# A change to a kernel

A Trainium2 kernel in raw Bass. Each change is traced through the code before it is run; then its result is given, and at the end why.

## The inputs

From the reference program:

~~~python
kernel_name = 'mk_recurrent_d2_jaxref_r8_99eb28'
~~~

The reference program's inputs, by name, type and shape:

~~~text
L0_attn_x: float32 [1, 2048, 128]
L0_attn_w_qkv: float32 [128, 384]
L0_attn_w_out: float32 [128, 128]
L0_attn_b_out: float32 [128]
L0_attn_gamma: float32 [128]
L0_attn_beta: float32 [128]
L0_ffn_attention_mask: float32 [4, 1, 512, 512]
L0_ffn_position_ids: int32 [4, 512]
L0_ffn_router_w: float32 [128, 1]
L0_ffn_router_b: float32 [1]
L0_ffn_wq: float32 [128, 128]
L0_ffn_wk: float32 [128, 128]
L0_ffn_wv: float32 [128, 128]
L0_ffn_wo: float32 [128, 128]
L0_ffn_w1: float32 [128, 512]
L0_ffn_w2: float32 [512, 128]
L0_ffn_ln1: float32 [128]
L0_ffn_ln2: float32 [128]
L1_attn_W_Q: float32 [16, 128, 64]
L1_attn_W_K: float32 [16, 128, 64]
L1_attn_W_V: float32 [16, 128, 64]
L1_attn_W_O: float32 [16, 64, 128]
L1_attn_b_Q: float32 [16, 64]
L1_attn_b_K: float32 [16, 64]
L1_attn_b_V: float32 [16, 64]
L1_attn_b_O: float32 [128]
L1_ffn_w_gate: int32 [384, 128]
L1_ffn_w_up: int32 [384, 128]
L1_ffn_w_down: int32 [128, 384]
~~~

## The kernel

This version passes the check below. Parts that the changes do not touch are left out, as marked.

~~~python
from contextlib import ExitStack
import math
import numpy as np
import concourse.bass as bass
from concourse import mybir
F32 = mybir.dt.float32
F32R = mybir.dt.float32r
BF16 = mybir.dt.bfloat16
I32 = mybir.dt.int32
ALU = mybir.AluOpType
ACT = mybir.ActivationFunctionType
AX_X = mybir.AxisListType.X
P = 128
S = 2048
D = 128
T = S // P
C = 512
NC = S // C
TC = C // P
H = 16
# ... lines 21 to 30 left out
SEL = S // 8 - 1
SLOTS = SEL + 1
NS = SLOTS // P
SELS = [P, SEL - P]
# ... lines 35 to 42 left out
NEG = -1e30
EXP_MAX = 80.0
class Chain:
    def __init__(self, engine, semaphore):
        self.engine, self.semaphore, self.steps = engine, semaphore, 0
    def __call__(self, instruction):
        instruction.then_inc(self.semaphore, 1)
        self.steps += 1
        self.engine.wait_ge(self.semaphore, self.steps)
def rsqrt_refine(link, nc, out, root, square, work):
    link(nc.vector.reciprocal(out, root))
    link(nc.vector.tensor_tensor(work, out, out, ALU.mult))
    link(nc.vector.tensor_tensor(work, work, square, ALU.mult))
    link(nc.vector.tensor_scalar(work, work, -0.5, 1.5, ALU.mult, ALU.add))
    link(nc.vector.tensor_tensor(out, out, work, ALU.mult))
class Shared:
    pass
def prepare(nc, a, sh):
    with ExitStack() as ctx:
        def sb(name, shape, dt=F32):
            return ctx.enter_context(nc.sbuf_tensor(name, shape, dt))
        def sem(name):
            return ctx.enter_context(nc.semaphore(name))
        wqkv = sb("wqkv", [P, 3 * D])
        w_parts = sb("w_parts", [P, 3, D])
        stats = sb("stats", [P, T, 6])
        moments = sb("moments", [P, T, 2])
        var_eps = sb("var_eps", [P, T])
        root = sb("root", [P, T])
# ... lines 72 to 83 stand in the diff
        ident_zero = sem("ident_zero")
        ident_done = sem("ident_done")
        var_done = sem("var_done")
        root_done = sem("root_done")
        norm_step = sem("norm_step")
        normed = sem("normed")
        turned = sem("turned")
        turned_out = sem("turned_out")
        projected = sem("projected")
        high_done = sem("high_done")
        low_done = sem("low_done")
        v_projected = sem("v_projected")
# ... lines 96 to 106 stand in the diff
            for c in range(NC):
# ... lines 108 to 115 stand in the diff
            sp.dma_start(pos_last[:, :], pos_dram[MP - 1:MP].partition_broadcast(P)).then_inc(router_loaded, 16)
            for m in range(2):
                for n in range(PARTS):
                    sp.wait_ge([high_done, low_done][n], NC * (m + 1))
                    to = sh.q_dram[:, n, :] if m == 0 else sh.k_dram[:, n, :, :]
                    sp.dma_start(to, parts[:, m, n, :].bitcast(F32)).then_inc(parts_stored, 16)
            sp.wait_ge(parts_stored, 16 * 2 * PARTS)
        @block.gpsimd
        def _(pool):
            nc.gpsimd.memset(sh.ident[:, :], 0.0).then_inc(ident_zero, 1)
            nc.gpsimd.memset(sh.ones[:, :], 1.0).then_inc(cs_done, 1)
            pool.wait_ge(ident_zero, 1)
            nc.gpsimd.affine_select(out=sh.ident[:, :], in_=sh.ident[:, :], compare_op=ALU.not_equal, fill=1.0,
                                    base=0, pattern=[[-1, P]], channel_multiplier=1).then_inc(ident_done, 1)
            pool.wait_ge(w_loaded, 16)
            for m in range(3):
# ... lines 132 to 137 stand in the diff
            for t in range(T):
                if t % TC == 0:
                    dve.wait_ge(x_loaded[t // TC], 16)
                stat = nc.vector.bn_stats(stats[:, t, :], sh.x[:, t, :])
# ... lines 142 to 145 left out
            nc.vector.tensor_scalar(var_eps[:, :], moments[:, :, 1], LN_EPS, None, ALU.add).then_inc(var_done, 1)
            dve.wait_ge(root_done, 1)
            rsqrt_refine(link, nc, rstd[:, :], root[:, :], var_eps[:, :], newton[:, :])
            for t in range(T):
                nc.vector.tensor_scalar(sh.xa[:, t, 0:D], sh.x[:, t, :], moments[:, t, 0:1], rstd[:, t:t + 1],
                                        ALU.subtract, ALU.mult).then_inc(normed, 1)
            dve.wait_ge(router_loaded, 64)
# ... lines 153 to 174 stand in the diff
            nc.scalar.activation(root[:, :], var_eps[:, :], ACT.Sqrt).then_inc(root_done, 1)
# ... lines 176 to 186 stand in the diff
            for t in range(T):
                pe.wait_ge(normed, t + 1)
                last = nc.tensor.transpose(bank[t // TC][:, (t % TC) * P:(t % TC + 1) * P], sh.xa[:, t, 0:D],
                                           sh.ident[:, :])
                if t % TC == TC - 1:
                    last.then_inc(turned, 1)
            pe.wait_ge(w_parted, 3)
# ... lines 194 to 211 stand in the diff
        q_parts = sh.q_dram[head].rearrange("j n s -> (j n) s")
        queue.dma_start(q_rows[h * ROWS0:(h + 1) * ROWS0, :].bitcast(F32),
                        q_parts.unsqueeze(0).to_broadcast([PARTS, PARTS * HD0, S])).then_inc(loaded, 16)
    k_parts = sh.k_dram[group * GH:(group + 1) * GH].rearrange("h n j s -> (h n j) s")
    queue.dma_start(k_rows[:, :].bitcast(F32),
                    k_parts.unsqueeze(1).to_broadcast([GH * PARTS * HD0, PARTS, S])).then_inc(loaded, 16)
def join_moments(nc, sh, src, t0, tiles):
    for t in range(t0, t0 + tiles):
        last = nc.vector.bn_stats(sh.stats[:, t, :], src[:, t, 0:D])
    return last
def join_variance(nc, link, sh, n, at, var_done):
    for t in range(at.start, at.stop):
        last = nc.vector.bn_aggr(sh.moments[:, n, t, :], sh.stats[:, t, :])
    link(last)
    nc.vector.tensor_scalar(sh.var_eps[:, n, at], sh.moments[:, n, at, 1], LN_EPS, None, ALU.add).then_inc(var_done, 1)
def join_refine(nc, link, sh, n, at, scaled):
    rsqrt_refine(link, nc, sh.rstd[:, n, at], sh.root[:, n, at], sh.var_eps[:, n, at], sh.newton[:, at])
    return nc.vector.scalar_tensor_tensor(out=sh.shift[:, n, at], in0=sh.moments[:, n, at, 0], scalar=-1.0,
                                          in1=sh.rstd[:, n, at], op0=ALU.mult, op1=ALU.mult).then_inc(scaled, 1)
def join_result(nc, link, sh, c, x_done):
    at = slice(c * TC, (c + 1) * TC)
    for t in range(c * TC, (c + 1) * TC):
        last = nc.gpsimd.tensor_scalar(sh.xa[:, t, 0:D], sh.xa[:, t, 0:D], sh.rstd[:, 0, t:t + 1],
                                       sh.shift[:, 0, t:t + 1], ALU.mult, ALU.add)
    link(last)
    link(nc.gpsimd.tensor_tensor(sh.xa[:, at, 0:D], sh.xa[:, at, 0:D], sh.g[:, at, :], ALU.mult))
    nc.gpsimd.tensor_tensor(sh.x[:, at, :], sh.x[:, at, :], sh.xa[:, at, 0:D], ALU.add).then_inc(x_done, 1)
def join_normal(nc, sh, c, normed):
    for t in range(c * TC, (c + 1) * TC):
        last = nc.gpsimd.tensor_scalar(sh.xa[:, t, 0:D], sh.x[:, t, :], sh.rstd[:, 1, t:t + 1],
                                       sh.shift[:, 1, t:t + 1], ALU.mult, ALU.add)
    last.then_inc(normed, 1)
def join_sum(nc, sh, c, mixed):
    at = slice(c * TC, (c + 1) * TC)
    return nc.vector.tensor_tensor(sh.xa[:, at, 0:D], mixed.rearrange("p (t d) -> p t d", d=D), sh.xa[:, at, 0:D], ALU.add)
def divide_turn(nc, dve, sh, turn, out_bank, den_step, steps, out_done):
# ... lines 248 to 250 left out
    nc.vector.tensor_scalar(sh.den[:, :, :], view[:, :, :, HD0], KERN_EPS * math.sqrt(HD0), None, ALU.add)\
# ... lines 252 to 255 left out
    nc.vector.tensor_tensor(heads.rearrange("p t (h j) -> p t h j", j=HD0), view[:, :, :, 0:HD0],
                            sh.den[:, :, :].unsqueeze(3).to_broadcast([P, TC, GH, HD0]), ALU.mult).then_inc(out_done, 1)
def attention0(nc, a, sh):
    with ExitStack() as ctx:
        def sb(name, shape, dt=F32):
            return ctx.enter_context(nc.sbuf_tensor(name, shape, dt))
        def sem(name):
            return ctx.enter_context(nc.semaphore(name))
# ... lines 264 to 296 left out
        normed = sem("o0_normed")
        bank = sh.bank
# ... lines 299 to 307 left out
        SPARE = [s for s in range(STEPS)
                 if s % T == DIVIDE and s >= T or s in AFTER and AFTER[s][1] in DVE_FULL or s < G * T and s % T == 12]
        ON_ACT = [2 * s + 1 for s in SPARE]
# ... lines 311 to 316 left out
        def _(sp):
            load_rows(sp, sh, 2, q_rows[2], k_rows[2], rows_loaded[2])
            load_rows(sp, sh, 3, q_rows[3], k_rows[3], rows_loaded[3])
            sp.dma_start(sh.w_out[:, :], a["L0_attn_w_out"]).then_inc(sh.join_loaded, 16)
            for n, name in enumerate(("b_out", "gamma", "beta")):
                sp.dma_start(sh.rows[:, n, :], a["L0_attn_" + name].partition_broadcast(P)).then_inc(sh.join_loaded, 16)
# ... lines 323 to 325 left out
            sp.dma_start(sh.w_int[:, 2, :], a["L1_ffn_w_down"]).then_inc(sh.join_loaded, 16)
# ... lines 327 to 416 left out
        def _(act):
            def copy_out(turn):
# ... lines 419 to 421 left out
                nc.scalar.copy(sh.o_sb[:, :], out_bank[turn % 2]).then_inc(out_copied, 1)
            def copy_rows(c):
# ... lines 424 to 426 left out
                nc.scalar.copy(oT[:, :], out_bank[1]).then_inc(oT_done, 1)
# ... lines 428 to 450 left out
        def _(dve):
            link = Chain(dve, join_step)
            def join(c, after):
# ... lines 454 to 457 left out
                elif after in STATS:
                    part = STATS.index(after)
                    dve.wait_ge(summed, c + 1)
                    join_moments(nc, sh, sh.xa, c * TC + 2 * part, 2).then_inc(stats_done, 1)
# ... lines 462 to 477 left out
            for s in range(STEPS):
# ... lines 479 to 481 left out
                for m in range(2):
                    n = 2 * s + m
                    if n not in ON_ACT:
# ... lines 485 to 494 left out
def routed0(nc, a, sh):
    with ExitStack() as ctx:
        def sb(name, shape, dt=F32):
            return ctx.enter_context(nc.sbuf_tensor(name, shape, dt))
        def sem(name):
            return ctx.enter_context(nc.semaphore(name))
# ... lines 501 to 503 left out
        INV_FREQ = [float(f) for f in np.float32(1.0) / np.float32(10000.0) ** (
            np.arange(0, HD0, 2, dtype=np.float32) / np.float32(HD0))]
        mask = sb("mask", [P, MT, MP])
        w_att = sh.w_heads[:, 1, 0:H // 2, :].rearrange("p h d -> p (h d)").rearrange("p (m d) -> p m d", d=D)
# ... lines 508 to 520 stand in the diff
        onehot = sb("onehot", [P, T, SLOTS])
        onehotT = sb("onehotT", [P, NS, S])
        row_last = sb("row_last", [P, SLOTS])
        mask_cols = sh.w_heads[:, 2, :, :].rearrange("p h d -> p (h d)").rearrange("p (c s) -> p c s", s=SLOTS)
        mask_sel = sb("mask_sel", [P, NS, SLOTS])
# ... lines 526 to 532 left out
        newton = sb("newton_sel", [P, 2, NS])
        hn = sb("hn", [P, NS, D])
        hnT = sb("hnT", [P, SLOTS])
        rope = sb("rope", [P, 2, 2 * H, HALF])
        qk = sb("qk", [P, NS, 2 * H, 2, HALF])
# ... lines 538 to 548 stand in the diff
            .rearrange("p (n k q) -> p n k q", k=NS, q=SLOTS)
        RING = T * P // (NS * SLOTS)
        top = sb("top", [P, H, NS])
        total = sb("total", [P, NS, H])
        o = sb("o_sel", [P, NS, D])
        oT = sb("oT", [P, SLOTS])
        x1 = sb("x1_sel", [P, NS, D])
        gate = mask_cols[:, 0:FT, :].rearrange("p c s -> p (c s)")
        proc = sb("proc", [P, NS, D])
        mask_loaded = sem("mask_loaded")
        att_loaded = sem("att_loaded")
# ... lines 560 to 569 stand in the diff
        gathered = sem("gathered")
        tail_summed = sem("tail_summed")
        tails_added = sem("tails_added")
        clamped = sem("clamped")
        placed = sem("placed")
# ... lines 575 to 606 left out
        bank = sh.bank
        weight = sh.xa[:, :, D]
        mask_dram = a["L0_ffn_attention_mask"][0, 0]
        block = ctx.enter_context(nc.Block())
        @block.sync
        def _(sp):
            sp.dma_start(mask[:, :, :], mask_dram.rearrange("(t p) c -> p t c", p=P)).then_inc(mask_loaded, 16)
            for n, name in enumerate(("wq", "wk", "wv", "wo")):
                sp.dma_start(w_att[:, n, :], a["L0_ffn_" + name]).then_inc(att_loaded, 16)
            sp.dma_start(ln_b[:, 0, :], a["L0_ffn_ln1"].partition_broadcast(P)).then_inc(att_loaded, 16)
            sp.dma_start(ln_b[:, 1, :], a["L0_ffn_ln2"].partition_broadcast(P)).then_inc(att_loaded, 16)
            load_rows(sp, sh, 0, sh.q_rows[0], sh.k_rows[0], sh.rows_loaded[0])
            sp.dma_start(w1, a["L0_ffn_w1"]).then_inc(mlp_loaded, 16)
            sp.dma_start(w2, a["L0_ffn_w2"].rearrange("(t p) d -> p t d", p=P)).then_inc(mlp_loaded, 16)
            load_rows(sp, sh, 1, sh.q_rows[1], sh.k_rows[1], sh.rows_loaded[1])
# ... lines 622 to 637 stand in the diff
            nc.gpsimd.affine_select(out=head_rows[:, :], in_=head_rows[:, :], compare_op=ALU.is_ge, fill=0.0,
                                    base=HD0 - 1, pattern=[[HD0, H]], channel_multiplier=-1)\
                .then_inc(consts_set, 1)
            nc.gpsimd.memset(sh.v_cols[:, :, :, HD0 + 1:VW], 0.0)
            nc.gpsimd.memset(sh.v_cols[:, :, :, HD0:HD0 + 1], 1.0)
# ... lines 643 to 649 stand in the diff
            nc.gpsimd.tensor_tensor(tails[:, 0, :], tails[:, 0, :], tails[:, 2, :], ALU.add).then_inc(tails_added, 1)
# ... lines 651 to 676 stand in the diff
            nc.vector.scalar_tensor_tensor(out=keep[:, :], in0=rank[:, :], scalar=float(SEL), in1=weight,
                                           op0=ALU.is_equal, op1=ALU.mult, accum_out=thr_part[:, :])\
                .then_inc(thr_ready, 1)
            dve.wait_ge(gathered, 1)
            link(nc.vector.tensor_copy(xs[:, :, :], sh.psum[:, 4:4 + NS, 0:D + 2]))
            def rms_squares(n, src):
                for s in range(NS):
                    last = nc.vector.tensor_tensor_reduce(out=hn[:, s, :], in0=src[:, s, 0:D], in1=src[:, s, 0:D],
                                                          scale=1.0, scalar=0.0, op0=ALU.mult, op1=ALU.add,
                                                          accum_out=square[:, n, s:s + 1])
                link(last)
                nc.vector.tensor_scalar(square[:, n, :], square[:, n, :], 1.0 / D, RMS_EPS, ALU.mult, ALU.add)\
                    .then_inc(square_ready, 1)
            def rms_scale(n, src):
                dve.wait_ge(root_done, n + 1)
                rsqrt_refine(link, nc, rms[:, n, :], root[:, n, :], square[:, n, :], newton[:, n, :])
                for s in range(NS):
                    nc.vector.scalar_tensor_tensor(out=hn[:, s, :], in0=src[:, s, 0:D], scalar=rms[:, n, s:s + 1],
                                                   in1=ln_b[:, n, :], op0=ALU.mult, op1=ALU.mult)\
                        .then_inc(hn_done, 1)
# ... lines 697 to 702 stand in the diff
            link(last)
            dve.wait_ge(att_loaded, 96)
            rms_scale(0, xs)
            dve.wait_ge(tail_summed, 1)
            dve.wait_ge(thr_spread, 1)
            link(nc.vector.tensor_scalar(keep[:, :], weight, bank[7][:, 0:1], None, ALU.is_le))
            nc.vector.scalar_tensor_tensor(out=row_last[:, :], in0=bank[7][:, SLOTS:2 * SLOTS],
                                           scalar=sh.ident[:, P - 1:P], in1=onehot[:, MT - 1, :],
                                           op0=ALU.mult, op1=ALU.add).then_inc(clamped, 1)
            take_turned(0, bank[6])
            link(nc.vector.tensor_scalar(turns[:, :, :], angle[:, :, :], 1.0 / (2.0 * math.pi), ROUND,
                                         ALU.mult, ALU.add))
            link(nc.vector.tensor_scalar(turns[:, :, :], turns[:, :, :], ROUND, None, ALU.subtract))
            for part in TWO_PI:
                link(nc.vector.scalar_tensor_tensor(out=angle[:, :, :], in0=turns[:, :, :], scalar=-part,
                                                    in1=angle[:, :, :], op0=ALU.mult, op1=ALU.add))
            link(nc.vector.tensor_scalar(trig[:, :, 0, :], angle[:, :, :], math.pi / 2, None, ALU.add))
            link(nc.vector.tensor_scalar(turns[:, :, :], trig[:, :, 0, :], 3.1415925, None, ALU.is_gt))
            link(nc.vector.scalar_tensor_tensor(out=trig[:, :, 1, :], in0=turns[:, :, :], scalar=-2.0 * math.pi,
                                                in1=trig[:, :, 0, :], op0=ALU.mult, op1=ALU.add))
# ... lines 723 to 726 left out
            for s in range(NS):
                dve.wait_ge(qkv_done, s + 1)
                both = bank[4 + s][:, 0:2 * D].rearrange("p (h two j) -> p h two j", two=2, j=HALF)
                sine = trig[:, s, 0:1, :].to_broadcast([P, 2 * H, HALF])
                cosine = trig[:, s, 1:2, :].to_broadcast([P, 2 * H, HALF])
                for half, op in ((0, ALU.subtract), (1, ALU.add)):
                    nc.vector.tensor_tensor(rope[:, 0, :, :], both[:, :, half, :], cosine, ALU.mult)
                    link(nc.vector.tensor_tensor(rope[:, 1, :, :], both[:, :, 1 - half, :], sine, ALU.mult))
                    link(nc.vector.tensor_tensor(qk[:, s, :, half, :], rope[:, 0, :, :], rope[:, 1, :, :], op))
                nc.vector.tensor_copy(vs[:, s, :], bank[4 + s][:, 2 * D:3 * D]).then_inc(roped, 1)
            dve.wait_ge(qk_turned, 1)
            nc.vector.tensor_copy(kT[:, :], bank[6][:, SLOTS:2 * SLOTS])
            for h in range(H):
                if h == T - MT:
                    dve.wait_ge(mask_taken, 1)
                    link(nc.vector.tensor_copy(mask_sel[:, :, :], bank[7].rearrange("p (s k) -> p s k", s=NS)))
                nc.vector.tensor_scalar(qT[:, (h + MT) % T, :], bank[6][:, 0:SLOTS], head_rows[:, h:h + 1], None,
                                        ALU.mult).then_inc(qkT_done, 1)
            def mask_scores(h):
                dve.wait_ge(scored, h + 1)
                for s in range(NS):
                    last = nc.vector.tensor_tensor_reduce(
                        out=prob[:, h, s, :], in0=bank[h % 2][:, s * SLOTS:s * SLOTS + SEL],
                        in1=mask_sel[:, s, 0:SEL], scale=1.0, scalar=-3.0e38, op0=ALU.add, op1=ALU.max,
                        accum_out=top[:, h, s:s + 1])
                link(last)
                nc.vector.tensor_scalar(top[:, h, :], top[:, h, :], -1.0, None, ALU.mult).then_inc(masked, 1)
# ... lines 754 to 759 left out
            for h in range(H + 2):
                if h < H:
# ... lines 762 to 765 left out
            dve.wait_ge(weighted, H)
            nc.vector.tensor_tensor(o[:, :, :].rearrange("p s (h j) -> p s h j", j=HD0),
                                    bank[4][:, 0:NS * D].rearrange("p (s h j) -> p s h j", s=NS, j=HD0),
                                    total[:, :, :].unsqueeze(3).to_broadcast([P, NS, H, HD0]), ALU.mult)\
                .then_inc(o_done, 1)
            dve.wait_ge(o_turned, 1)
            nc.vector.tensor_copy(oT[:, :], bank[5][:, 0:SLOTS]).then_inc(oT_done, 1)
            dve.wait_ge(mixed, 1)
            link(nc.vector.tensor_tensor(x1[:, :, :], bank[6][:, 0:NS * D].rearrange("p (s d) -> p s d", s=NS),
                                         xs[:, :, 0:D], ALU.add))
# ... lines 776 to 784 left out
            for c in range(NC):
                dve.wait_ge(scattered, c + 1)
                for j in range(TC):
                    t = c * TC + j
                    last = nc.vector.scalar_tensor_tensor(out=sh.g[:, t, :], in0=sh.xa[:, t, 0:D],
                                                          scalar=keep[:, t:t + 1], in1=bank[c][:, j * P:(j + 1) * P],
                                                          op0=ALU.mult, op1=ALU.add)
                last.then_inc(combined, 1)
        @block.scalar
        def _(act):
            def take_placed(s, chunks):
                for c in chunks:
                    act.wait_ge(placed, s * NC + c + 1)
                    nc.scalar.copy(onehotT[:, s, c * C:(c + 1) * C], bank[c]).then_inc(placed_out, 1)
            act.wait_ge(square_ready, 1)
            nc.scalar.activation(root[:, 0, :], square[:, 0, :], ACT.Sqrt).then_inc(root_done, 1)
            take_placed(0, range(NC))
            nc.scalar.activation(idle[:, :], sh.ones[:, 0:1], ACT.Sin)
# ... lines 803 to 805 left out
            take_placed(1, range(2, NC))
            for n in range(2):
                act.wait_ge(cols_taken, n + 1)
                nc.scalar.copy(mask_cols[:, 2 * n:2 * n + 2, :], bank[n].rearrange("p (c s) -> p c s", c=2))\
                    .then_inc(cols_out, 1)
            for h in range(H):
                act.wait_ge(masked, h + 1)
                for s in range(NS):
                    last = nc.scalar.activation(prob[:, h, s, :], prob[:, h, s, :], ACT.Exp, bias=top[:, h, s:s + 1],
                                                accum_out=total[:, s, h:h + 1])
# ... lines 816 to 819 left out
            nc.scalar.activation(gate[:, :], sh.psum[:, 0:2, :].rearrange("p b c -> p (b c)"), ACT.Gelu_apprx_tanh)\
                .then_inc(gated, 1)
            for c in range(NC):
                act.wait_ge(combined, c + 1)
# ... lines 824 to 842 stand in the diff
                    last = nc.tensor.matmul(bank[4 + s][:, 0:D + 2], onehot[:, t, s * P:(s + 1) * P], sh.xa[:, t, :],
                                            start=(t == 0), stop=(t == T - 1))
            last.then_inc(gathered, 1)
            pe.wait_ge(tails_added, 1)
            nc.tensor.matmul(bank[7][:, SLOTS:2 * SLOTS], sh.ones[:, :], tails[:, 0, :], start=True, stop=True)\
                .then_inc(tail_summed, 1)
            pe.wait_ge(thr_ready, 1)
            nc.tensor.matmul(bank[7][:, 0:1], sh.ones[:, :], thr_part[:, :], start=True, stop=True)\
                .then_inc(thr_spread, 1)
            def place(s, chunks):
                for c in chunks:
                    if s:
                        pe.wait_ge(placed_out, (s - 1) * NC + c + 1)
                    for j in range(TC):
                        t = c * TC + j
                        last = nc.tensor.transpose(bank[c][:, j * P:(j + 1) * P], onehot[:, t, s * P:(s + 1) * P],
                                                   sh.ident[:, :])
                    last.then_inc(placed, 1)
            def turn_hn(n, turn_bank):
                for s in range(NS):
                    pe.wait_ge(hn_done, n * NS + s + 1)
                    last = nc.tensor.transpose(turn_bank[:, s * P:(s + 1) * P], hn[:, s, :], sh.ident[:, :])
                last.then_inc(hn_turned, 1)
                pe.wait_ge(hnT_done, n + 1)
            place(0, range(NC))
# ... lines 868 to 872 left out
            place(1, range(2, NC))
            pe.wait_ge(mask_loaded, 16)
            pe.wait_ge(clamped, 1)
            pe.wait_ge(placed_out, NC + 2)
            def rows(r):
                return row_last[:, :] if r == MT - 1 else onehot[:, r, :]
            def mask_columns(c):
                for r in range(MT):
                    last = nc.tensor.matmul(bank[c // 2][:, (c % 2) * SLOTS:(c % 2 + 1) * SLOTS],
# ... lines 882 to 965 left out
def between(nc, a, sh):
    with ExitStack() as ctx:
        def sb(name, shape, dt=F32):
            return ctx.enter_context(nc.sbuf_tensor(name, shape, dt))
        def sem(name):
            return ctx.enter_context(nc.semaphore(name))
# ... lines 972 to 993 left out
        pool_step = sem("pool_step_j")
        x_done = sem("x_done")
        normed = sem("normed_j")
# ... lines 997 to 1006 left out
        bank = sh.bank
# ... lines 1008 to 1011 left out
        def _(pe):
            def turn_xn(c):
                if c == LAST:
                    pe.wait_ge(normed, 1)
# ... lines 1016 to 1082 left out
        def _(act):
# ... lines 1084 to 1087 left out
            def take_xn(c):
                act.wait_ge(xn_turned, c + 1)
                nc.scalar.copy(sh.x_high[:, c * C:(c + 1) * C], bank[c]).then_inc(x_high_done, 1)
                nc.scalar.copy(sh.xnT[:, c * C:(c + 1) * C], bank[c]).then_inc(xnT_done, 1)
# ... lines 1092 to 1104 left out
            nc.scalar.copy(sh.o_sb[:, :], last_bank).then_inc(out_copied, 1)
            take_xn(0)
            for n in range(3):
                act.wait_ge(w_turned, n + 1)
                nc.scalar.copy(wT_int[:, n, :] if n < 2 else wT[:, :], bank[4 + n][:, 0:F1]).then_inc(wT_done, 1)
            act.wait_ge(o_turned, 1)
            nc.scalar.copy(oT[:, :], bank[LAST]).then_inc(oT_done, 1)
# ... lines 1112 to 1125 left out
            nc.scalar.copy(sh.w_high[:, :, :, :], sh.w_heads[:, 0:2, :, :]).then_inc(w_high_done, 1)
# ... lines 1127 to 1190 left out
def second_constants(nc, link, sh, scratch):
    HALF = [slice(0, HD1), slice(HD1, 2 * HD1)]
    for m in range(2):
        masks = scratch[:, m * C:(m + 1) * C].rearrange("p (k h c) -> p k h c", k=2, h=2)
        link(nc.gpsimd.memset(masks, 0.0))
        link(nc.gpsimd.affine_select(out=masks[:, 0, :, :], in_=masks[:, 0, :, :], compare_op=ALU.is_ge,
                                     fill=NEG, base=-m * HD1, pattern=[[HD1, 2], [-1, P]], channel_multiplier=1))
        link(nc.gpsimd.affine_select(out=masks[:, 1, :, :], in_=masks[:, 1, :, :],
                                     compare_op=ALU.not_equal, fill=1.0, base=-m * HD1,
                                     pattern=[[HD1, 2], [-1, P]], channel_multiplier=1))
# ... lines 1201 to 1204 left out
    for m in range(2):
        link(nc.gpsimd.affine_select(out=sh.own_tile[:, :, :], in_=sh.own_tile[:, :, :], compare_op=ALU.not_equal,
                                     fill=1.0, base=-m * HD1, pattern=[[-1, TC], [0, P]], channel_multiplier=1))
def load_heads_start(sp, a, sh):
# ... lines 1209 to 1214 left out
    sp.dma_start(sh.row_o[:, :], a["L1_attn_b_O"].partition_broadcast(P)).then_inc(sh.row_loaded, 16)
    sp.dma_start(sh.wo[:, :, :], a["L1_attn_W_O"].rearrange("(n two) d m -> (two d) n m", two=2))\
        .then_inc(sh.wo_loaded, 16)
def attention1(nc, a, sh, out):
    with ExitStack() as ctx:
        def sb(name, shape, dt=F32):
            return ctx.enter_context(nc.sbuf_tensor(name, shape, dt))
        def sem(name):
            return ctx.enter_context(nc.semaphore(name))
        W = HD1
        HALF = [slice(0, W), slice(W, 2 * W)]
        NP = H // 2
        PR = 6
# ... lines 1228 to 1278 left out
        bias = sb("bias", [P, 3, NP])
# ... lines 1280 to 1285 left out
        prob = sb("prob1", [P, PR, 2, C])
# ... lines 1287 to 1293 left out
        consts_set = sem("consts1_set")
# ... lines 1295 to 1313 left out
        bank = sh.bank
# ... lines 1315 to 1334 left out
        def _(sp):
            for c in range(NC):
                sp.wait_ge(result_done, c + 1)
                sp.dma_start(out[0].rearrange("(t p) d -> p t d", p=P)[:, c * TC:(c + 1) * TC, :],
                             attn[:, c * TC:(c + 1) * TC, :]).then_inc(stored, 16)
            sp.wait_ge(stored, 16 * NC)
        @block.gpsimd
        def _(pool):
            nc.gpsimd.memset(neg_max[:, :, :, :], 0.0).then_inc(consts_set, 1)
            def hide_later(s):
# ... lines 1345 to 1348 left out
                nc.gpsimd.affine_select(out=block, in_=block, compare_op=ALU.is_ge, fill=0.0, base=0,
                                        pattern=[[0, 2], [1, P]], channel_multiplier=-1).then_inc(hidden_later, 1)
            for s, (hp, qc, kt) in enumerate(STEP):
# ... lines 1352 to 1367 left out
                if kt == 0:
                    nc.gpsimd.tensor_copy(sums, prob[:, s % PR, :, :]).then_inc(summed, 1)
# ... lines 1370 to 1372 left out
                else:
                    pool.wait_ge(summed, s)
                    nc.gpsimd.tensor_tensor(sums, sums, prob[:, s % PR, :, q0:C], ALU.add).then_inc(summed, 1)
        @block.tensor
        def _(pe):
# ... lines 1378 to 1466 left out
            def fill(unit):
# ... lines 1468 to 1507 left out
        def _(act):
# ... lines 1509 to 1539 left out
            def copy_out(g):
                act.wait_ge(weighted, CHUNK_LAST[g] + 1)
                if g >= 2:
                    act.wait_ge(unit_filled, AT["mix", (g - 2) // NC, (g - 2) % NC] + 1)
                nc.scalar.copy(z[:, g % 2, :], out_bank).then_inc(z_copied, 1)
# ... lines 1545 to 1563 left out
        def _(dve):
# ... lines 1565 to 1595 left out
            def spread_maxima(hp, c):
# ... lines 1597 to 1599 left out
                nc.vector.tensor_tensor(max_rows[:, at].rearrange("r (j c) -> r j c", j=TC),
                                        unit_both[n % RING][:, 0, 0:P].unsqueeze(1).to_broadcast([P, TC, P]),
                                        own_tile[:, :, :], ALU.mult).then_inc(unit_freed[n % RING], 1)
            def scale(g):
# ... lines 1604 to 1607 left out
                nc.vector.tensor_tensor(z[:, g % 2, :], z[:, g % 2, :], inv[:, :], ALU.mult).then_inc(scaled, 1)
            def add_mixed(hp, qc):
# ... lines 1610 to 1612 left out
                nc.vector.tensor_tensor(attn[:, tiles, :], unit_both[n % RING][:, 0, :].rearrange("p (t d) -> p t d", d=D),
                                        attn[:, tiles, :], ALU.add).then_inc(unit_freed[n % RING], 1)
# ... lines 1615 to 1628 left out
            dve.wait_ge(consts_set, 1)
# ... lines 1630 to 1634 left out
            nc.vector.tensor_copy(attn[:, :, :], row_o[:, :].unsqueeze(1).to_broadcast([P, T, D])).then_inc(bias_spread, 1)
# ... lines 1636 to 1646 left out
INPUTS = [
    "L0_attn_x", "L0_attn_w_qkv", "L0_attn_w_out", "L0_attn_b_out", "L0_attn_gamma", "L0_attn_beta",
    "L0_ffn_attention_mask", "L0_ffn_position_ids", "L0_ffn_router_w", "L0_ffn_router_b", "L0_ffn_wq", "L0_ffn_wk",
# ... lines 1650 to 1653 left out
def build(nc, a, out):
    with ExitStack() as ctx:
        sh = Shared()
        def sb(name, shape, dt=F32):
            return ctx.enter_context(nc.sbuf_tensor(name, shape, dt))
        sh.x = sb("x", [P, T, D])
        sh.xa = sb("xa", [P, T, D + 2])
        sh.xnT = sb("xnT", [P, S])
        sh.g = sb("g", [P, T, D])
        sh.w_heads = sb("w_heads", [P, 3, H, HD1])
        sh.w_high, sh.w_low = (sb(name, [P, 2, H, HD1], F32R) for name in ("w_high", "w_low"))
        sh.x_high, sh.x_low = (sb(name, [P, S], F32R) for name in ("x_high", "x_low"))
        sh.wo = sb("wo", [P, H // 2, D])
        sh.row_o = sb("row_o", [P, D])
        sh.causal, sh.ident_b = (sb(name, [P, 2, P], BF16) for name in ("causal", "ident_b"))
        sh.ones_r = sb("ones_r", [P, P], F32R)
        sh.own_tile = sb("own_tile", [P, TC, P])
        sh.bias_rows = sb("bias_rows", [H // 2, 3 * P])
        sh.bias_loaded, sh.heads_loaded, sh.row_loaded, sh.wo_loaded = (
            ctx.enter_context(nc.semaphore(name))
            for name in ("bias_loaded", "heads_loaded", "row_loaded", "wo_loaded"))
        sh.ident = sb("ident", [P, P])
        sh.ones = sb("ones", [P, P])
        sh.psum = ctx.enter_context(nc.psum_tensor("psum", [P, 8, C], F32))
        sh.bank = [sh.psum[:, b, :] for b in range(8)]
        sh.q_dram = nc.dram_tensor("q_dram", [D, PARTS, S], F32, kind="Internal").ap()
        sh.k_dram = nc.dram_tensor("k_dram", [H, PARTS, HD0, S], F32, kind="Internal").ap()
        with ExitStack() as layer0:
            def sb0(name, shape, dt=F32):
                return layer0.enter_context(nc.sbuf_tensor(name, shape, dt))
            sh.v0 = sb0("v0", [P, T, D])
            sh.v_cols = sb0("v_cols0", [P, T, GH, VW])
# ... lines 1686 to 1693 stand in the diff
            sh.w_out = sb0("w_out", [P, D])
            sh.rows = sb0("rows", [P, 3, D])
            sh.w_int = sb0("w_int", [P, 3, F1], I32)
            sh.stats = sb0("stats_j", [P, T, 6])
# ... lines 1698 to 1701 left out
            sh.join_loaded = layer0.enter_context(nc.semaphore("join_loaded"))
# ... lines 1703 to 1705 left out
def kernel(**inputs):
# ... lines 1707 to 1710 left out
    for name in INPUTS:
        array = np.ascontiguousarray(inputs[name])
        arrays["in_" + name] = array
        a[name] = nc.dram_tensor("in_" + name, array.shape, mybir.dt.from_np(array.dtype), kind="ExternalInput").ap()
    out = nc.dram_tensor("out", (1, S, D), F32, kind="ExternalOutput").ap()
# ... lines 1716 to 1718 left out
~~~

## The check

Each version is built for the chip and then run in the instruction-level simulator with its race detector on. The run must end, and the outputs must be finite and agree with the reference within bounds. A version can fail by a data race, a semaphore race, a deadlock, NaN or inf, wrong values, a read of memory that it has not written, or a refusal by the build. The simulator fills memory that was never written with NaN and refuses most reads of bytes that still belong to an earlier tile.

## Change 1, to the kernel above

~~~diff
--- before.py
+++ after.py
@@ -72,12 +72,13 @@
         rstd = sb("rstd", [P, T])
         newton = sb("newton", [P, T])
         parts = sb("parts", [P, 2, PARTS, S], F32R)
-        router_b = sb("router_b", [P, D])
+        router = sb("router", [P, 1])
+        router_b = sb("router_b", [P, P])
         bias_b = sb("bias_b", [P, 1])
         pos_own = sb("pos_own", [P, MT], I32)
         pos_last = sb("pos_last", [P, 1], I32)
-        product = sb("product", [P, T, D])
-        logit = sb("logit", [P, T])
+        counted = sb("counted", [P, 2, S], BF16)
+        w_row = sh.g[:, :, :].rearrange("p t d -> p (t d)")
         x_loaded = [sem(f"x_loaded{c}") for c in range(NC)]
         w_loaded = sem("w_loaded")
         w_parted = sem("w_parted")
@@ -96,11 +97,21 @@
         v_out = sem("v_out")
         parts_stored = sem("parts_stored")
         router_loaded = sem("router_loaded")
-        logit_done = sem("logit_done")
+        router_spread = sem("router_spread")
+        row_made = sem("row_made")
+        row_out = sem("row_out")
+        column_made = sem("column_made")
+        column_out = sem("column_out")
+        compared = sem("compared")
+        rows_counted = sem("rows_counted")
+        equal_found = sem("equal_found")
+        pool_step = sem("prepare_pool_step")
         cs_done = sem("cs_done")
         pos_dram = a["L0_ffn_position_ids"][0]
         x_view = a["L0_attn_x"][0].rearrange("(t p) d -> p t d", p=P)
         bank = sh.bank
+        ON_ACT = 9
+        V_BANK = [1, 2, 3, 1]
         block = ctx.enter_context(nc.Block())
         @block.sync
         def _(sp):
@@ -108,8 +119,7 @@
                 sp.dma_start(sh.x[:, c * TC:(c + 1) * TC, :], x_view[:, c * TC:(c + 1) * TC, :])\
                     .then_inc(x_loaded[c], 16)
             sp.dma_start(wqkv[:, :], a["L0_attn_w_qkv"]).then_inc(w_loaded, 16)
-            sp.dma_start(router_b[:, :], a["L0_ffn_router_w"].rearrange("d o -> (o d)").partition_broadcast(P))\
-                .then_inc(router_loaded, 16)
+            sp.dma_start(router[:, :], a["L0_ffn_router_w"]).then_inc(router_loaded, 16)
             sp.dma_start(bias_b[:, :], a["L0_ffn_router_b"].partition_broadcast(P)).then_inc(router_loaded, 16)
             sp.dma_start(pos_own[:, :], pos_dram.rearrange("(t p) -> p t", p=P),
                          allow_slow_non_contiguous=True).then_inc(router_loaded, 16)
@@ -132,6 +142,23 @@
                 nc.gpsimd.tensor_copy(w_parts[:, m, :].rearrange("d (h j) -> d h j", j=HD0),
                                       wqkv[:, :].rearrange("d (h c j) -> d c h j", c=3, j=HD0)[:, m])\
                     .then_inc(w_parted, 1)
+            pool.wait_ge(router_loaded, 64)
+            nc.gpsimd.tensor_copy(router_b[:, :], router[:, 0:1].to_broadcast([P, P])).then_inc(router_spread, 1)
+            link = Chain(pool, pool_step)
+            nc.gpsimd.iota(sh.iota[:, :], pattern=[[1, SLOTS]], base=0, channel_multiplier=0,
+                           allow_small_or_imprecise_dtypes=True)
+            nc.gpsimd.iota(sh.before[:, :], pattern=[[P, T]], base=0, channel_multiplier=0,
+                           allow_small_or_imprecise_dtypes=True)
+            nc.gpsimd.memset(sh.one_b[:, :], 1.0)
+            nc.gpsimd.memset(sh.minus_b[:, :], -1.0)
+            pool.wait_ge(row_out, NC)
+            pool.wait_ge(column_out, 1)
+            for t in range(T):
+                last = nc.gpsimd.tensor_scalar(sh.equal[:, t, :], w_row[:, t * P:(t + 1) * P], sh.xa[:, t, D:D + 1], None,
+                                               ALU.is_equal)
+            link(last)
+            nc.gpsimd.affine_select(out=sh.equal[:, :, :], in_=sh.equal[:, :, :], compare_op=ALU.is_gt, fill=0.0,
+                                    base=0, pattern=[[0, T], [1, P]], channel_multiplier=-1).then_inc(equal_found, 1)
         @block.vector
         def _(dve):
             link = Chain(dve, norm_step)
@@ -153,22 +180,25 @@
             nc.vector.tensor_copy(sh.xa[:, 0:MT, D + 1], pos_own[:, :])
             nc.vector.tensor_copy(sh.xa[:, MT:T, D + 1], pos_last[:, 0:1].to_broadcast([P, T - MT]))
             for n in range(2 * NC):
-                for t in range(n * T // (2 * NC), (n + 1) * T // (2 * NC)):
-                    dve.wait_ge(normed, t + 1)
-                    nc.vector.tensor_tensor_reduce(out=product[:, t, :], in0=sh.xa[:, t, 0:D], in1=router_b[:, :],
-                                                   scale=1.0, scalar=0.0, op0=ALU.mult, op1=ALU.add,
-                                                   accum_out=logit[:, t:t + 1]).then_inc(logit_done, 1)
                 m, c = n // NC, n % NC
                 at = slice(c * C, (c + 1) * C)
                 dve.wait_ge(high_done, n + 1)
-                nc.vector.tensor_tensor(parts[:, m, 1, at], bank[4 + n % 2], parts[:, m, 0, at].bitcast(F32),
+                nc.vector.tensor_tensor(parts[:, m, 1, at], bank[4 + c], parts[:, m, 0, at].bitcast(F32),
                                         ALU.subtract).then_inc(low_done, 1)
-            dve.wait_ge(logit_done, T)
-            nc.vector.tensor_scalar(sh.xa[:, :, D], logit[:, :], bias_b[:, 0:1], None, ALU.add)
-            for c in range(NC):
-                dve.wait_ge(v_projected, c + 1)
-                nc.vector.tensor_copy(sh.v0[:, c * TC:(c + 1) * TC, :],
-                                      bank[6 + c % 2].rearrange("p (t d) -> p t d", d=D)).then_inc(v_out, 1)
+            dve.wait_ge(column_made, 1)
+            nc.vector.tensor_copy(sh.xa[:, :, D], bank[0][:, 0:T]).then_inc(column_out, 1)
+            dve.wait_ge(column_out, 1)
+            dve.wait_ge(row_out, NC)
+            for t in range(T):
+                at = slice(sh.LARGER[t], sh.LARGER[t + 1])
+                if t < ON_ACT:
+                    nc.vector.tensor_scalar(sh.larger[:, at], w_row[:, t * P:S], sh.xa[:, t, D:D + 1], None, ALU.is_gt)\
+                        .then_inc(compared, 1)
+                else:
+                    last = nc.vector.tensor_scalar(sh.larger[:, at], w_row[:, t * P:S], sh.xa[:, t, D:D + 1], None,
+                                                   ALU.is_gt, ALU.add, accum_out=sh.counts[:, t:t + 1])
+                    if t < T - 1:
+                        last.then_inc(compared, 1)
         @block.scalar
         def _(act):
             act.wait_ge(var_done, 1)
@@ -176,11 +206,25 @@
             for c in range(NC):
                 act.wait_ge(turned, c + 1)
                 nc.scalar.copy(sh.xnT[:, c * C:(c + 1) * C], bank[c]).then_inc(turned_out, 1)
+            act.wait_ge(router_loaded, 64)
             for n in range(2 * NC):
                 m, c = n // NC, n % NC
                 at = slice(c * C, (c + 1) * C)
                 act.wait_ge(projected, n + 1)
-                nc.scalar.copy(parts[:, m, 0, at], bank[4 + n % 2]).then_inc(high_done, 1)
+                nc.scalar.copy(parts[:, m, 0, at], bank[4 + c]).then_inc(high_done, 1)
+                if m == 0:
+                    act.wait_ge(row_made, c + 1)
+                    nc.scalar.activation(w_row[:, at], bank[c], ACT.Identity, bias=bias_b[:, 0:1]).then_inc(row_out, 1)
+            for c in range(NC):
+                act.wait_ge(v_projected, c + 1)
+                nc.scalar.copy(sh.v0[:, c * TC:(c + 1) * TC, :],
+                               bank[V_BANK[c]].rearrange("p (t d) -> p t d", d=D)).then_inc(v_out, 1)
+            for t in range(ON_ACT):
+                act.wait_ge(compared, t + 1)
+                if t >= 2:
+                    act.wait_ge(rows_counted, t - 1)
+                nc.scalar.activation(counted[:, t % 2, 0:S - t * P], sh.larger[:, sh.LARGER[t]:sh.LARGER[t + 1]], ACT.Identity,
+                                     accum_out=sh.counts[:, t:t + 1]).then_inc(rows_counted, 1)
         @block.tensor
         def _(pe):
             pe.wait_ge(ident_done, 1)
@@ -194,18 +238,37 @@
             for n in range(2 * NC):
                 m, c = n // NC, n % NC
                 pe.wait_ge(turned_out, c + 1)
-                if n >= 2:
-                    pe.wait_ge(low_done, n - 1)
-                nc.tensor.matmul(bank[4 + n % 2], w_parts[:, m, :], sh.xnT[:, c * C:(c + 1) * C],
+                if m:
+                    pe.wait_ge(low_done, c + 1)
+                nc.tensor.matmul(bank[4 + c], w_parts[:, m, :], sh.xnT[:, c * C:(c + 1) * C],
                                  start=True, stop=True).then_inc(projected, 1)
+                if m == 0:
+                    pe.wait_ge(router_spread, 1)
+                    nc.tensor.matmul(bank[c], router_b[:, :], sh.xnT[:, c * C:(c + 1) * C], start=True, stop=True)\
+                        .then_inc(row_made, 1)
+            pe.wait_ge(row_out, NC)
+            for t in range(T):
+                last = nc.tensor.matmul(bank[0][:, t:t + 1], w_row[0:1, t * P:(t + 1) * P], sh.ones[0:1, 0:1],
+                                        start=True, stop=True)
+            last.then_inc(column_made, 1)
             for c in range(NC):
-                if c >= 2:
-                    pe.wait_ge(v_out, c - 1)
+                if c == NC - 1:
+                    pe.wait_ge(v_out, 1)
                 for j in range(TC):
                     t = c * TC + j
-                    last = nc.tensor.matmul(bank[6 + c % 2][:, j * P:(j + 1) * P], sh.xnT[:, t * P:(t + 1) * P],
+                    last = nc.tensor.matmul(bank[V_BANK[c]][:, j * P:(j + 1) * P], sh.xnT[:, t * P:(t + 1) * P],
                                             w_parts[:, 2, :], start=True, stop=True)
                 last.then_inc(v_projected, 1)
+            pe.wait_ge(low_done, NC + 1)
+            pe.wait_ge(equal_found, 1)
+            for later in range(T):
+                pe.wait_ge(compared, max(later, 1))
+                for t in range(later):
+                    at = sh.LARGER[t] + (later - t) * P
+                    nc.tensor.matmul(bank[4][:, later:later + 1], sh.larger[:, at:at + P], sh.one_b[:, :],
+                                     start=(t == 0), stop=False)
+                nc.tensor.matmul(bank[4][:, later:later + 1], sh.equal[:, later, :], sh.minus_b[:, :],
+                                 start=(later == 0), stop=True)
 def load_rows(queue, sh, group, q_rows, k_rows, loaded):
     for h in range(GH):
         head = slice((group * GH + h) * HD0, (group * GH + h + 1) * HD0)
@@ -508,13 +571,11 @@
         w1 = sh.w_heads[:, 0, 0:H // 2, :].rearrange("p h d -> p (h d)")
         w2 = sh.w_heads[:, 0, H // 2:H, :].rearrange("p h d -> p (h d)").rearrange("p (f d) -> p f d", d=D)
         ln_b = sb("ln_b", [P, 2, D])
-        iota = sb("iota", [P, SLOTS])
-        lower = sb("lower", [P, P])
+        iota = sh.iota
         head_rows = sb("head_rows", [P, H])
         freq = sb("freq", [P, HALF])
         diag = sb("diag", [P, T, P])
-        counts = sb("counts", [P, 2, T])
-        before = sb("before", [P, T])
+        counts, before = sh.counts, sh.before
         rank = sb("rank", [P, T])
         thr_part = sb("thr_part", [P, 1])
         keep = sb("keep", [P, T])
@@ -538,11 +599,8 @@
         vs = sb("vs", [P, NS, D])
         kT = sb("kT", [P, SLOTS])
         qT = onehot
-        LARGER = [t * S - P * (t * (t - 1) // 2) for t in range(T + 1)]
-        prob_room = sb("prob", [P, max(H * NS * SEL, LARGER[T] // 2)])
+        prob_room = sh.prob_room
         prob = prob_room[:, 0:H * NS * SEL].rearrange("p (h s k) -> p h s k", h=H, s=NS)
-        larger = prob_room[:, 0:LARGER[T] // 2].bitcast(BF16)
-        one_b = sb("one_b", [P, 1], BF16)
         idle = sb("idle", [P, 1])
         tails = prob_room[:, 0:(T - MT) // 2 * SLOTS].rearrange("p (t s) -> p t s", s=SLOTS)
         probT = diag[:, :, :].rearrange("p t c -> p (t c)")\
@@ -560,10 +618,6 @@
         mlp_loaded = sem("mlp_loaded")
         pool_step = sem("pool_step")
         consts_set = sem("consts_set")
-        diag_done = sem("diag_done")
-        spread = sem("spread")
-        compared = sem("compared")
-        column_summed = sem("column_summed")
         ranked = sem("ranked")
         thr_ready = sem("thr_ready")
         thr_spread = sem("thr_spread")
@@ -622,16 +676,8 @@
         @block.gpsimd
         def _(pool):
             link = Chain(pool, pool_step)
-            nc.gpsimd.iota(iota[:, :], pattern=[[1, SLOTS]], base=0, channel_multiplier=0,
-                           allow_small_or_imprecise_dtypes=True)
-            nc.gpsimd.iota(before[:, :], pattern=[[P, T]], base=0, channel_multiplier=0,
-                           allow_small_or_imprecise_dtypes=True)
-            nc.gpsimd.memset(one_b[:, :], 1.0)
             for n in range(HALF):
                 nc.gpsimd.memset(freq[:, n:n + 1], INV_FREQ[n])
-            link(nc.gpsimd.memset(lower[:, :], 1.0))
-            link(nc.gpsimd.affine_select(out=lower[:, :], in_=lower[:, :], compare_op=ALU.is_gt, fill=0.0,
-                                         base=0, pattern=[[-1, P]], channel_multiplier=1))
             link(nc.gpsimd.memset(head_rows[:, :], 1.0 / math.sqrt(HD0)))
             link(nc.gpsimd.affine_select(out=head_rows[:, :], in_=head_rows[:, :], compare_op=ALU.is_ge, fill=0.0,
                                          base=0, pattern=[[-HD0, H]], channel_multiplier=1))
@@ -643,7 +689,6 @@
             nc.gpsimd.tensor_copy(sh.v_cols[:, :, :, 0:HD0],
                                   sh.v0[:, :, 0:GH * HD0].rearrange("p t (h j) -> p t h j", j=HD0))
             pool.wait_ge(ranked, T)
-            pool.wait_ge(column_summed, 1)
             link(nc.gpsimd.tensor_tensor(tails[:, :, :], onehot[:, MT:MT + 6, :], onehot[:, MT + 6:T, :], ALU.add))
             link(nc.gpsimd.tensor_tensor(tails[:, 0:3, :], tails[:, 0:3, :], tails[:, 3:6, :], ALU.add))
             link(nc.gpsimd.tensor_tensor(tails[:, 0, :], tails[:, 0, :], tails[:, 1, :], ALU.add))
@@ -651,26 +696,8 @@
         @block.vector
         def _(dve):
             link = Chain(dve, step)
-            for t in range(T):
-                nc.vector.tensor_scalar(diag[:, t, :], sh.ident[:, :], sh.xa[:, t, D:D + 1], None, ALU.mult)\
-                    .then_inc(diag_done, 1)
-            dve.wait_ge(spread, 1)
-            dve.wait_ge(consts_set, 1)
-            every = sh.psum[:, 0:NC, :].rearrange("p b c -> p (b c)")
-            for t in range(T):
-                own = sh.xa[:, t, D:D + 1]
-                nc.vector.tensor_scalar(larger[:, LARGER[t]:LARGER[t + 1]], every[:, t * P:S], own, None, ALU.is_gt,
-                                        ALU.add, accum_out=counts[:, 0, t:t + 1]).then_inc(compared, 1)
-            for t in range(T):
-                last = nc.vector.scalar_tensor_tensor(out=diag[:, t, :], in0=every[:, t * P:(t + 1) * P],
-                                                      scalar=sh.xa[:, t, D:D + 1], in1=lower[:, :],
-                                                      op0=ALU.is_equal, op1=ALU.mult,
-                                                      accum_out=counts[:, 1, t:t + 1])
-            link(last)
-            link(nc.vector.tensor_tensor(rank[:, :], counts[:, 0, :], counts[:, 1, :], ALU.add))
-            link(nc.vector.tensor_tensor(rank[:, :], rank[:, :], before[:, :], ALU.add))
-            dve.wait_ge(column_summed, 1)
-            link(nc.vector.tensor_tensor(rank[:, 1:T], rank[:, 1:T], bank[4][:, 1:T], ALU.subtract))
+            link(nc.vector.tensor_tensor(rank[:, :], counts[:, :], before[:, :], ALU.add))
+            link(nc.vector.tensor_tensor(rank[:, :], rank[:, :], bank[4][:, 0:T], ALU.subtract))
             for t in range(T):
                 nc.vector.tensor_scalar(onehot[:, t, :], iota[:, :], rank[:, t:t + 1], None, ALU.is_equal)\
                     .then_inc(ranked, 1)
@@ -697,6 +724,7 @@
             def take_turned(n, turn_bank):
                 dve.wait_ge(hn_turned, n + 1)
                 nc.vector.tensor_copy(hnT[:, :], turn_bank[:, 0:SLOTS]).then_inc(hnT_done, 1)
+            dve.wait_ge(consts_set, 1)
             rms_squares(0, xs)
             for s in range(NS):
                 last = nc.vector.tensor_scalar(angle[:, s, :], freq[:, :], xs[:, s, D + 1:D + 2], None, ALU.mult)
@@ -824,19 +852,6 @@
                 nc.scalar.activation(sh.g[:, c * TC:(c + 1) * TC, :], sh.g[:, c * TC:(c + 1) * TC, :], ACT.Silu)
         @block.tensor
         def _(pe):
-            for t in range(T):
-                pe.wait_ge(diag_done, t + 1)
-                last = nc.tensor.matmul(bank[t // TC][:, (t % TC) * P:(t % TC + 1) * P], sh.ones[:, :], diag[:, t, :],
-                                        start=True, stop=True)
-            last.then_inc(spread, 1)
-            pe.wait_ge(consts_set, 1)
-            for later in range(1, T):
-                pe.wait_ge(compared, later)
-                for t in range(later):
-                    at = LARGER[t] + (later - t) * P
-                    last = nc.tensor.matmul(bank[4][:, later:later + 1], larger[:, at:at + P], one_b[:, :],
-                                            start=(t == 0), stop=(t == later - 1))
-            last.then_inc(column_summed, 1)
             pe.wait_ge(ranked, T)
             for s in range(NS):
                 for t in range(T):
@@ -1686,8 +1701,18 @@
             sh.q_rows = [sh.x_high, sb0("q_rows1", [P, S], F32R)]
             sh.k_rows = [sh.x_low, sb0("k_rows1", [P, S], F32R)]
             sh.rows_loaded = [layer0.enter_context(nc.semaphore(f"rows_loaded{n}")) for n in range(2)]
-            prepare(nc, a, sh)
-            routed0(nc, a, sh)
+            with ExitStack() as routing:
+                def sbr(name, shape, dt=F32):
+                    return routing.enter_context(nc.sbuf_tensor(name, shape, dt))
+                sh.LARGER = [t * S - P * (t * (t - 1) // 2) for t in range(T + 1)]
+                sh.prob_room = sbr("prob", [P, max(H * NS * SEL, sh.LARGER[T] // 2)])
+                sh.larger = sh.prob_room[:, 0:sh.LARGER[T] // 2].bitcast(BF16)
+                sh.equal = sbr("equal", [P, T, P], BF16)
+                sh.counts, sh.before = (sbr(name, [P, T]) for name in ("counts", "before"))
+                sh.iota = sbr("iota", [P, SLOTS])
+                sh.one_b, sh.minus_b = (sbr(name, [P, 1], BF16) for name in ("one_b", "minus_b"))
+                prepare(nc, a, sh)
+                routed0(nc, a, sh)
             sh.o0 = sb0("o0", [P, 2, TC, G * GH * HD0])
             sh.o_sb = sb0("o_sb", [P, C])
             sh.den = sb0("den", [P, TC, GH])
~~~

### Trace

1. Diff in order.
 - Prepare tiles: `router` [P,1], `router_b` [P,P], `counted` BF16 [P,2,S] in; `product`, `logit` out; `w_row` is a view of `sh.g`.
 - Semaphores: row, column, compare, equal and count ones in; `logit_done` out. `V_BANK=[1,2,3,1]`, `ON_ACT=9`.
 - Sync: router weights are loaded as a column.
 - Pool: spread of the router, `iota`, `before`, `one_b`, `minus_b`, `equal`.
 - Vector: projections read bank `4+c`; the logits column comes from bank 0; `larger` is filled here.
 - Scalar: `w_row`, the `v0` copies, nine row counts.
 - PE: router rows in banks 0..3, column in bank 0, V in banks 1,2,3,1, count sums in bank 4.
 - `routed0`: the diag spread, compare, `lower` and `column_summed` go; rank is three terms.
 - `build`: a `routing` stack holds `prob`, `equal`, `counts`, `before`, `iota` and the two constants.

2. Router load. `router_loaded` still gets four DMAs (router, bias, pos_own, pos_last), so 64 is every increment. Pool and scalar wait for 64 before reading `router` and `bias_b`. The source [D,1] matches [P,1] in shape. `router_b[d,m]=router[d]`, so `matmul(bank[c], router_b, xnT)` puts the same logit row in every partition.

3. Banks 0..3, c=0. PE waits `turned_out` 1, so scalar has finished reading bank 0; after `router_spread` the row matmul writes bank 0 and increments `row_made`. Scalar waits `row_made` 1 and writes `w_row[:,0:512]`. c=3 is alike on bank 3. The 16 column matmuls wait `row_out` 4, so every read of banks 0..3 has ended. Each uses K=1, M=128, N=1 at partition 0; each `start=True` clears bits, not data, by the Trainium skill's PSUM page, so earlier columns survive.

4. Is `sh.ones` written before this new PE read? Pool memsets it before the affine_select carrying `ident_done`, and before the copy carrying `router_spread`. Each Q7 core finishes its share of one instruction before its next, and completion needs all eight cores. PE's waits therefore cover it.

5. Banks 4..7. n=0..3 write banks 4..7. n=4 rewrites bank 4 after `low_done` 1, which follows `high_done` 1, so both readers are through. n=7 waits `low_done` 4. Vector reads bank `4+c` after `high_done` n+1. No collision is left.

6. V: c=0 writes bank 1 after `row_out` 4; c=1,2 use banks 2,3; c=3 returns to bank 1 with `v_out` ≥ 1. Scalar reads banks 1,2,3,1 in that order. Vector meanwhile reads only bank 0.

7. Column and compare. `column_out` has one increment, waited by both vector and Pool, and both also wait `row_out` 4. `compared` is incremented for t=0..14, giving 15. PE asks max(later,1): 1,1,2,...,15. At later=8 it needs `larger` 0..7, and `compared` 8 supplies exactly those. At later=15 it needs 0..14. Tile 15 has no later tile to feed.

8. Could scalar's counts collide? t=0 and t=1 use slots 0 and 1; t=2 waits `rows_counted` 1, when t=0 is done; t=8 waits 7, when t=6 is done. `compared` reaches 9 for the last. `counts` columns 0..8 are scalar's, 9..15 vector's, so all 16 are written once.

9. Bank 4 sums. The last earlier use is n=4; `low_done` NC+1=5 is its vector read, after the scalar one. For later=0 the only matmul has `start=True, stop=True`. For later=1: t=0 starts, then the `equal` matmul accumulates and stops. Later=15 has fifteen plus one. Groups are consecutive, so a `start` never clears the bits of an open group.

10. Arithmetic. `before` is 128t. `larger` of an earlier tile summed over partitions counts earlier items smaller than i, so 128t minus it counts earlier ones that are larger or equal. `affine_select` keeps m-p>0, thus p<m: equal items earlier in the tile. With -1 and then a subtraction it adds them. This is the old rank, ties included. Column and row agree bit for bit, since the column is row 0 times 1.0. The logit sum order changes by rounding only; a flipped selection would need a near tie.

11. Deadlock check. Pool's `router_spread` precedes its `row_out` wait. PE's row matmul needs that; scalar's `row_made` c+1 follows `projected` c+1. PE's V at c=3 needs scalar's first V copy. PE's last section needs Pool's `equal_found`, which needs vector's column, which needs PE's column matmuls, issued earlier. No cycle.

12. Block boundary. The final bank 4 matmul, `counts` and `v0` have no explicit wait before `routed0`. Ending a block must join the engines: the old version's last `v0` copy by vector was likewise read by Pool in the next block with no wait, and that version passes under the race detector. The same boundary serves here.

13. Removed waits. `consts_set` now precedes `rms_squares`, before `freq` is read in `angle`. `head_rows` comes later still. `iota` and `before` come from the earlier block. Pool's `tails` overwrite `larger`, whose readers all sit in `prepare`; `ranked` T still guards `onehot`. The gather into bank 4 waits `ranked` 16, which follows the linked read of bank 4. `diag` now survives only through `probT`; its readers are in lines left out, as are its writers.

14. Space, with HD1=64, VW=32, MT=4. Global tiles: 88704 B. `v0`, `v_cols0`, `q_rows1`, `k_rows1`: 32768, so 121472. Routing: 34816+4096+128+1024+4=40068, so 161540. Prepare adds about 45400, near 206950. `routed0` adds about 66216, near 227756, against 224 KiB = 229376. Is the 208 KiB figure binding? The former `routed0` was near 224200 and passes, so the 208 KiB figure is not binding here. Growth is about 3554 B. It fits, narrowly.

15. Operands. Bf16 stationary pairs with bf16 moving; the accumulators are fp32; Pool touches only SBUF. `w_row` over `sh.g` is dead before `routed0` writes `g`. A bf16 `affine_select` is new in the printed lines, and the Trainium skill does not say it is barred.

16. Weighing: no fault was found. The riskiest access is the bank 4 count sum over recycled banks, closed by `pe.wait_ge(low_done, NC + 1)` with `pe.wait_ge(compared, max(later, 1))`. The remaining doubts are the narrow space total and the hidden `probT` lines. The forecast is a pass.

Verdict before the run: it passes the check (chance of passing: 84 in 100).

### Result

The version passed the check. It also gave the right result on a Trainium2 chip.

## Why change 1 passed

A near version failed with a data race:

~~~text
RaceCondition: Single-core race (core 0)
READ(freq) without proper synchronization with prior op WRITE(freq) which is Pool instruction #34, but this READ is only synchronized with Pool instructions through #33.
Prior Instruction I-577 :  PL Memset out=[dt.float32@freq_set:[[4, 128], [1, 1]]] mode=Const constant=1065353216 
[cut]
~~~

From that version to this one:

~~~diff
--- before.py
+++ after.py
@@ -106,5 +106,4 @@
         rows_counted = sem("rows_counted")
         equal_found = sem("equal_found")
-        columns_counted = sem("columns_counted")
         pool_step = sem("prepare_pool_step")
         cs_done = sem("cs_done")
@@ -197,6 +196,8 @@
                         .then_inc(compared, 1)
                 else:
-                    nc.vector.tensor_scalar(sh.larger[:, at], w_row[:, t * P:S], sh.xa[:, t, D:D + 1], None, ALU.is_gt,
-                                            ALU.add, accum_out=sh.counts[:, t:t + 1]).then_inc(compared, 1)
+                    last = nc.vector.tensor_scalar(sh.larger[:, at], w_row[:, t * P:S], sh.xa[:, t, D:D + 1], None,
+                                                   ALU.is_gt, ALU.add, accum_out=sh.counts[:, t:t + 1])
+                    if t < T - 1:
+                        last.then_inc(compared, 1)
         @block.scalar
         def _(act):
@@ -267,7 +268,6 @@
                     nc.tensor.matmul(bank[4][:, later:later + 1], sh.larger[:, at:at + P], sh.one_b[:, :],
                                      start=(t == 0), stop=False)
-                last = nc.tensor.matmul(bank[4][:, later:later + 1], sh.equal[:, later, :], sh.minus_b[:, :],
-                                        start=(later == 0), stop=True)
-            last.then_inc(columns_counted, 1)
+                nc.tensor.matmul(bank[4][:, later:later + 1], sh.equal[:, later, :], sh.minus_b[:, :],
+                                 start=(later == 0), stop=True)
 def load_rows(queue, sh, group, q_rows, k_rows, loaded):
     for h in range(GH):
@@ -725,4 +725,5 @@
                 dve.wait_ge(hn_turned, n + 1)
                 nc.vector.tensor_copy(hnT[:, :], turn_bank[:, 0:SLOTS]).then_inc(hnT_done, 1)
+            dve.wait_ge(consts_set, 1)
             rms_squares(0, xs)
             for s in range(NS):
@@ -762,5 +763,4 @@
                     link(nc.vector.tensor_tensor(qk[:, s, :, half, :], rope[:, 0, :, :], rope[:, 1, :, :], op))
                 nc.vector.tensor_copy(vs[:, s, :], bank[4 + s][:, 2 * D:3 * D]).then_inc(roped, 1)
-            dve.wait_ge(consts_set, 1)
             dve.wait_ge(qk_turned, 1)
             nc.vector.tensor_copy(kT[:, :], bank[6][:, SLOTS:2 * SLOTS])
~~~

The change deletes the vector compare loop, and with it the `dve.wait_ge(consts_set, 1)` that used to stand before every later vector read of Pool's constants. Pool still writes `freq` in `routed0` by `nc.gpsimd.memset(freq[:, n:n + 1], INV_FREQ[n])`, and vector reads it in `nc.vector.tensor_scalar(angle[:, s, :], freq[:, :], ...)`. This version restores the wait just before `rms_squares(0, xs)`, ahead of that read. `consts_set` is raised by the later `head_rows` affine_select on Pool, which follows linked instructions after the memsets.

In the near version the wait stood only before `dve.wait_ge(qk_turned, 1)`, far past the `angle` read. Its message says so: the read of `freq` is ordered with Pool only through #33, while the write is #34. The constant 1065353216 is the bit pattern of 1.0, equal to `INV_FREQ[0]`, so I-577 is likely the first memset of the loop. The message does not print the reader; the `angle` instruction is likely it.

The rule comes from the message and from the skill page: engines run unsynchronised and need a semaphore for a cross-engine dependency. The other differences, a removed `columns_counted` and one fewer `compared` increment, do not touch `freq`.

The trace in hindsight. The forecast was right. Step 13 decided it: it listed the wait lost with the removed block and found `consts_set` before the `freq` read. Step 16 named the bank 4 sum as riskiest; the near run shows that the moved wait was the fragile place.

Step 6 is false in "Vector meanwhile reads only bank 0": vector may still be reading banks 4 to 7 for the low parts, since PE's last projection waits only `low_done` 4; none is a V bank. Step 14 is false in "Growth is about 3554 B": the printed tiles give 4096 + 2 - 512 - 64 = 3522 B.

Step 14's total rested on left-out sizes, and step 13's `probT` remark on left-out lines. The pass settles the space, bf16 `affine_select` and block boundary doubts in this build and simulator; the chip result was also right.

To carry over. When a block of code is removed from one engine, list the waits it contained and find, for each buffer they covered, the first later read or write on that engine, or on an engine that waits on its increments. Where the write stands in the same block, a wait that covers it must stand before that read, not merely somewhere in the block.
